# A change to a kernel

A Trainium2 kernel in raw Bass. Each change is traced through the code before it is run; then its result is given, and at the end why.

## The inputs

The reference program's inputs, by name, type and shape:

~~~text
x: float32 [128, 32, 128]
cond_1024: float32 [128, 128]
L0_cond_Wx: float32 [128, 128]
L0_cond_Wh: float32 [128, 128]
L0_cond_b: float32 [128]
L0_ffn_w_gate: float32 [384, 128]
L0_ffn_w_up: float32 [384, 128]
L0_ffn_w_down: float32 [128, 384]
~~~

## The kernel

This version passes the check below. Parts that the changes do not touch are left out, as marked.

~~~python
from contextlib import ExitStack
import concourse.bass as bass
from concourse import mybir
F32 = mybir.dt.float32
F32R = mybir.dt.float32r
ALU = mybir.AluOpType
ACT = mybir.ActivationFunctionType
AX = mybir.AxisListType
P = 128
EXACT = 11
GRID = 2.0 ** -19
GRID_BIAS = 1.5 * 2.0 ** 23 * GRID
COND_SCALE = 8.0
Q4 = 4
RING = 8
TANH_CLAMP = 7.99881172180175781
TANH_SMALL = 0.0004
TANH_NUM = [-2.76076847742355e-16, 2.00018790482477e-13, -8.60467152213735e-11,
            5.12229709037114e-08, 1.48572235717979e-05, 6.37261928875436e-04,
            4.89352455891786e-03]
TANH_DEN = [1.19825839466702e-06, 1.18534705686654e-04, 2.26843463243900e-03,
            4.89352518554385e-03]
ROUND_BIAS = 1.5 * 2.0 ** 23
SETUP_ZEROED = 8
SETUP_DONE = SETUP_ZEROED + 4 + 2 * 7 + 2 * 7 + 2
TAIL_OPS = 9 + 6 * 17 + 24
def exact_steps(nc, x_sb, hsT, ident, x, cond, Wx, Wh, b):
    with ExitStack() as ctx:
        def sb(name, shape, dt=F32):
            return ctx.enter_context(nc.sbuf_tensor(name, shape, dt))
        def psum(name, shape):
            return ctx.enter_context(nc.psum_tensor(name, shape, F32))
        def sem(name):
            return ctx.enter_context(nc.semaphore(name))
        products = [psum(f"products{i}", [P, 2, Q4, P]) for i in range(2)]
# ... lines 36 to 47 left out
        p1 = [sb(f"p1_{i}", [P, 2, Q4, P]) for i in range(2)]
        H = sb("H", [P, RING, 2, P])
        H_moved = sb("H_moved", [P, 2, P])
        A = sb("A", [P, 2, P])
        low = sb("low", [P, 2, P])
        r = sb("r", [P, 2, P])
        shift = [sb(f"shift{i}", [P, 2, P]) for i in range(2)]
        h_now = sb("h_now", [P, P])
        b_rows = sb("b_rows", [P, P])
        hscale = sb("hscale", [P, 1])
        spare = [EXACT + 1]
        def in_spare(shape):
            slots = 1
            for n in shape[1:-1]:
                slots *= n
            v = hsT[:, spare[0]:spare[0] + slots, :]
            spare[0] += slots
            assert spare[0] <= hsT.shape[1]
            if len(shape) == 2:
                return v.rearrange("p a n -> p (a n)")
            if len(shape) == 5:
                return v.rearrange("p (a b c) n -> p a b c n", a=shape[1], b=shape[2])
            return v
        z, zc, sq, small1 = (in_spare([P, P]) for _ in range(4))
        poly, prod, rsum, back = (in_spare([P, 2, P]) for _ in range(4))
        cross = in_spare([P, 2, 2, 2, P])
        sq_split = H[:, 1, :, :].bitcast(F32R)
        poly_split = H[:, 2:4, :, :].bitcast(F32R)
        coef = sb("coef", [P, 7, 2])
        small = sb("small", [P, P])
        w_piece = [H[:, 2 * c:2 * c + 2, :, :].bitcast(F32R).rearrange("p a b h -> p (a b) h") for c in range(2)]
        mask = sb("mask", [P, 32])
        x_in, cond_in, w_in, b_in = sem("x_in"), sem("cond_in"), sem("w_in"), sem("b_in")
        mask_ready = sem("mask_ready")
        setup_done = sem("setup_done")
        act_setup = sem("act_setup")
        split_ready = sem("split_ready")
        x_high = sem("x_high")
        x_low = sem("x_low")
# ... lines 87 to 99 left out
        tanh_op = sem("tanh_op")
        LINKS = P
        BLOCKS = LINKS // RING
        QUADS = LINKS // Q4
        CREDIT = RING
        SHIFTS = BLOCKS + 3
        block = ctx.enter_context(nc.Block())
        @block.sync
        def _(sp):
            sp.dma_start(x_sb[:, :, :], x).then_inc(x_in, 16)
            sp.dma_start(h_now[:, :], cond).then_inc(cond_in, 16)
            for c, W in enumerate((Wx, Wh)):
                for q in range(4):
                    sp.dma_start(p1[c][32 * q:32 * q + 32, 0, :, :],
                                 W.rearrange("(g j) h -> j g h", j=32)).then_inc(w_in, 16)
            sp.dma_start(b_rows[:, :], b.partition_broadcast(P)).then_inc(b_in, 16)
        @block.gpsimd
        def _(pool):
            nc.gpsimd.memset(mask[:, :], 0.0).then_inc(mask_ready, 1)
            nc.gpsimd.memset(ident[:, :], 0.0).then_inc(mask_ready, 1)
# ... lines 120 to 129 left out
            with pool.Fori(0, EXACT) as t:
                pool.wait_ge(x_high, t + 1)
                nc.gpsimd.tensor_tensor(x_now[:, :, :, 32:64], x_sb[:, bass.ds(t, 1), :]
                                        .rearrange("p t (g j) -> p g t j", j=32).broadcast_to([P, 4, 2, 32]),
                                        x_now[:, :, :, 0:32].bitcast(F32), ALU.subtract).then_inc(x_low, 1)
                pool.wait_ge(carried, 2 * CREDIT + t * (2 * LINKS))
                pool.wait_ge(shift_made, t * SHIFTS + 3)
                nc.gpsimd.tensor_tensor(H[:, RING - 1, :, :], shift[0][:, :, :], shift[0][:, :, :],
                                        ALU.add).then_inc(moved, 1)
                with pool.Fori(0, BLOCKS // 2) as i:
                    for half in range(2):
# ... lines 141 to 143 left out
                        nc.gpsimd.tensor_tensor(H_moved[:, :, :], H[:, RING - 1, :, :], shift[1 - half][:, :, :],
                                                ALU.add).then_inc(moved, 1)
                        for m in range(RING):
                            k = i * (2 * RING) + (half * RING + m)
# ... lines 148 to 154 left out
                            nc.gpsimd.tensor_tensor(
                                H[:, m, :, :], H_moved[:, :, :] if m == 0 else H[:, m - 1, :, :],
                                p1[m // Q4][:, :, m % Q4, :], ALU.add).then_inc(grid_sum, 1)
        @block.scalar
        def _(act):
            act.wait_ge(x_in, 16)
            act.wait_ge(setup_done, SETUP_DONE)
            with act.Fori(0, EXACT) as t:
                nc.scalar.copy(x_now[:, :, :, 0:32], x_sb[:, bass.ds(t, 1), :]
                               .rearrange("p t (g j) -> p g t j", j=32).broadcast_to([P, 4, 2, 32])).then_inc(x_high, 1)
                act.wait_ge(transposed, t + 1)
                for c in range(2):
# ... lines 167 to 173 left out
                with act.Fori(0, BLOCKS) as i:
                    for u in range(2):
                        act.wait_ge(p1_ready, t * QUADS + i * 2 + (u + 1))
                        act.wait_ge(grid_sum, t * LINKS + i * RING + (u * Q4 + Q4))
                        nc.scalar.copy(p1[u][:, :, :, :], products[u][:, :, :, :]).then_inc(p1_copied, 1)
            act.wait_ge(transposed, EXACT + 1)
            nc.scalar.copy(hsT[:, EXACT, :], state_T[:, 0:P]).then_inc(state_stored, 1)
        @block.tensor
        def _(pe):
            ones_quad = ones[:, :, :].broadcast_to([P, Q4, P])
            def transpose_state():
                nc.tensor.transpose(state_T[:, 0:P], h_now[:, :], ident[:, :]).then_inc(transposed, 1)
            pe.wait_ge(mask_ready, 7)
            pe.wait_ge(setup_done, SETUP_DONE)
            with pe.Fori(0, EXACT) as t:
                pe.wait_ge(split_ready, t + 1)
                pe.wait_ge(x_low, t + 1)
                for c, split in ((0, x_now), (1, h_split)):
                    for g in range(4):
                        nc.tensor.transpose(split_T[:, c, g, :],
                                            split[:, g, :, :].bitcast(F32).rearrange("p a b -> p (a b)"),
                                            ident[:, :])
                transpose_state()
                for g in range(4):
                    with pe.Fori(0, 4) as i:
                        pe.wait_ge(stationary_ready, t * 2 + 2)
                        for u in range(2):
                            pe.wait_ge(low_done, t * (2 * LINKS) + i * (2 * RING) + 2 * (g * 32 + u * Q4 + Q4))
                            for c in range(2):
                                out = products[u][:, c, :, :]
                                rhs = moving[c][:, g, bass.ds(i * RING + u * Q4, Q4), :]
                                nc.tensor.matmul(out, bias_in[:, :], ones_quad, start=True, stop=False)
                                nc.tensor.matmul(out, st_all[c][:, g, :], rhs, start=False, stop=False)
                                last = nc.tensor.matmul(out, bias_out[:, :], ones_quad, start=False, stop=True)
                            last.then_inc(p1_ready, 1)
                            pe.wait_ge(p1_copied, t * QUADS + i * 2 + (g * 8 + u + 1))
                            for c in range(2):
                                out = products[u][:, c, :, :]
                                rhs = moving[c][:, g, bass.ds(i * RING + u * Q4, Q4), :]
                                for st in (st_hh, st_hl, st_ll):
                                    last = nc.tensor.matmul(out, st[c][:, g, :], rhs, start=False,
                                                            stop=(st is st_ll), skip_group_check=True)
                            last.then_inc(p2_ready, 1)
            pe.wait_ge(split_ready, EXACT + 1)
            pe.wait_ge(state_stored, EXACT)
            transpose_state()
        @block.vector
        def _(dve):
            n_setup = [0]
            def setup(ins):
                n_setup[0] += 1
                ins.then_inc(setup_done, 1)
                dve.wait_ge(setup_done, n_setup[0])
            def f(ap):
                return ap.bitcast(F32)
            for c in range(2):
                for st in (st_hh, st_hl, st_ll):
# ... lines 231 to 243 left out
            for c in range(2):
                w = p1[c][:, 0, :, :]
                setup(nc.vector.tensor_copy(w_piece[c][:, :, :], w))
                for q in (1, 2):
                    s = slice(32 * q, 32 * q + 32)
                    setup(nc.vector.tensor_tensor(w_piece[c][s, :, :], w[s, :, :],
                                                  f(w_piece[c][s, :, :]), ALU.subtract))
                for g in range(4):
                    setup(nc.vector.tensor_tensor(
                        moving[c][:, g, :, :],
                        f(w_piece[c][:, g, :]).rearrange("p (a h) -> p a h", a=1).broadcast_to([P, 32, P]),
                        mask[:, :].rearrange("p (k a) -> p k a", a=1).broadcast_to([P, 32, P]), ALU.mult))
            dve.wait_ge(cond_in, 16)
            setup(nc.vector.tensor_scalar(h_now[:, :], h_now[:, :], 1.0 / COND_SCALE, None, ALU.mult))
            n_op = [0]
            now = [None]
            def op(ins):
                n_op[0] += 1
                ins.then_inc(tanh_op, 1)
                dve.wait_ge(tanh_op, now[0] * TAIL_OPS + n_op[0] if now[0] is not None else n_op[0])
            hv = h_now[:, :].rearrange("p (g a j) -> p g a j", a=1, j=32).broadcast_to([P, 4, 2, 32])
            h_hi, h_lo = h_split[:, :, :, 0:32], h_split[:, :, :, 32:64]
            setup(nc.vector.tensor_copy(h_hi, hv))
            nc.vector.tensor_tensor(h_lo, hv, f(h_hi), ALU.subtract) \
                .then_inc(split_ready, 1)
            assert n_setup[0] == SETUP_DONE
            nc.vector.memset(A[:, :, :], 0.0).then_inc(carried, 2 * CREDIT)
            nc.vector.memset(low[:, :, :], 0.0).then_inc(low_done, 2 * CREDIT)
            nc.vector.memset(r[:, :, :], 0.0).then_inc(grid_sum, CREDIT)
            dve.wait_ge(b_in, 16)
            with dve.Fori(0, EXACT) as t:
                now[0] = t
                n_op[0] = 0
                dve.wait_ge(carried, 2 * CREDIT + t * (2 * LINKS))
                dve.wait_ge(low_done, 2 * CREDIT + t * (2 * LINKS))
                nc.vector.memset(A[:, :, :], 0.0).then_inc(shift_made, 1)
                nc.vector.memset(shift[0][:, :, :], 0.0).then_inc(shift_made, 1)
                nc.vector.memset(shift[1][:, :, :], 0.0).then_inc(shift_made, 1)
                with dve.Fori(0, BLOCKS // 2) as i:
                    for half in range(2):
                        dve.wait_ge(shift_made, t * SHIFTS + i * 2 + (half + 3))
                        dve.wait_ge(carried, 2 * CREDIT + t * (2 * LINKS) + i * (4 * RING) + half * 2 * RING)
                        nc.vector.tensor_tensor(A[:, :, :], A[:, :, :], shift[1 - half][:, :, :],
                                                ALU.subtract).then_inc(shifted, 1)
                        dve.wait_ge(shifted, t * BLOCKS + i * 2 + (half + 1))
                        for m in range(RING):
# ... lines 290 to 292 left out
                            if m == Q4:
                                dve.wait_ge(carried, 2 * CREDIT + t * (2 * LINKS) + k * 2)
                                nc.vector.tensor_scalar(shift[half][:, :, :], A[:, :, :], GRID_BIAS, -GRID_BIAS,
                                                        ALU.add, ALU.add).then_inc(shift_made, 1)
                            for c in range(2):
                                if m:
                                    dve.wait_ge(carried, 2 * CREDIT + t * (2 * LINKS) + k * 2 + (c - 1))
                                nc.vector.tensor_tensor(low[:, c, :], A[:, c, :], products[m // Q4][:, c, m % Q4, :],
                                                        ALU.subtract).then_inc(low_done, 1)
                            dve.wait_ge(grid_sum, CREDIT + t * LINKS + k + 1)
                            for c in range(2):
                                dve.wait_ge(low_done, 2 * CREDIT + t * (2 * LINKS) + k * 2 + (c + 1))
                                nc.vector.tensor_tensor(r[:, c, :], H[:, m, c, :], low[:, c, :],
                                                        ALU.add).then_inc(rounded, 1)
                            for c in range(2):
                                dve.wait_ge(rounded, t * (2 * LINKS) + k * 2 + (c + 1))
                                nc.vector.tensor_tensor(A[:, c, :], r[:, c, :], H[:, m, c, :],
                                                        ALU.subtract).then_inc(carried, 1)
                dve.wait_ge(shift_made, t * SHIFTS + SHIFTS)
                op(nc.vector.tensor_tensor(zc[:, :], r[:, 0, :], b_rows[:, :], ALU.add))
                op(nc.vector.scalar_tensor_tensor(out=z[:, :], in0=r[:, 1, :], scalar=hscale[:, 0:1],
                                                  in1=zc[:, :], op0=ALU.mult, op1=ALU.add))
                op(nc.vector.memset(hscale[:, :], 1.0))
                op(nc.vector.tensor_scalar(zc[:, :], z[:, :], -TANH_CLAMP, TANH_CLAMP, ALU.max, ALU.min))
                op(nc.vector.tensor_tensor(sq[:, :], zc[:, :], zc[:, :], ALU.mult))
                def split(dst_hi, dst_lo, src):
                    op(nc.vector.tensor_copy(dst_hi, src))
                    op(nc.vector.tensor_tensor(dst_lo, src, f(dst_hi), ALU.subtract))
                split(sq_split[:, 0, :], sq_split[:, 1, :], sq[:, :])
                op(nc.vector.memset(poly[:, 0, :], TANH_NUM[0]))
                op(nc.vector.memset(poly[:, 1, :], TANH_DEN[0]))
                sq_b = sq[:, :].rearrange("p (a n) -> p a n", a=1)
                for j in range(1, 7):
                    lanes = 1 if j < 4 else 2
                    shape = [P, lanes, P]
                    v = poly[:, 0:lanes, :]
                    add = coef[:, j, 0:lanes].rearrange("p (a b) -> p a b", b=1).broadcast_to(shape)
                    split(poly_split[:, 0, 0:lanes, :], poly_split[:, 1, 0:lanes, :], v)
                    op(nc.vector.tensor_tensor(prod[:, 0:lanes, :], sq_b.broadcast_to(shape), v, ALU.mult))
                    op(nc.vector.tensor_tensor(rsum[:, 0:lanes, :], prod[:, 0:lanes, :], add, ALU.add))
                    op(nc.vector.tensor_tensor(back[:, 0:lanes, :], rsum[:, 0:lanes, :], add, ALU.subtract))
                    for s in range(2):
                        sp_ = f(sq_split[:, s, :]).rearrange("p (a n) -> p a n", a=1).broadcast_to(shape)
                        for u in range(2):
                            op(nc.vector.tensor_tensor(cross[:, s, u, 0:lanes, :], sp_,
                                                       f(poly_split[:, u, 0:lanes, :]), ALU.mult))
                    rest = cross[:, 0, 0, 0:lanes, :]
                    op(nc.vector.tensor_tensor(rest, rest, back[:, 0:lanes, :], ALU.subtract))
                    for s, u in ((0, 1), (1, 0), (1, 1)):
                        op(nc.vector.tensor_tensor(rest, rest, cross[:, s, u, 0:lanes, :], ALU.add))
                    op(nc.vector.tensor_tensor(back[:, 0:lanes, :], rsum[:, 0:lanes, :],
                                               back[:, 0:lanes, :], ALU.subtract))
                    op(nc.vector.tensor_tensor(back[:, 0:lanes, :], add, back[:, 0:lanes, :], ALU.subtract))
                    op(nc.vector.tensor_tensor(rest, rest, back[:, 0:lanes, :], ALU.add))
                    op(nc.vector.tensor_tensor(v, rsum[:, 0:lanes, :], rest, ALU.add))
                num, den, rcp, q0, rem = poly[:, 0, :], poly[:, 1, :], prod[:, 0, :], prod[:, 1, :], back[:, 0, :]
                op(nc.vector.tensor_tensor(num, zc[:, :], num, ALU.mult))
                op(nc.vector.reciprocal(rcp, den))
                op(nc.vector.tensor_tensor(q0, num, rcp, ALU.mult))
                split(poly_split[:, 0, 0, :], poly_split[:, 1, 0, :], q0)
                split(poly_split[:, 0, 1, :], poly_split[:, 1, 1, :], den)
                first = True
                for s in range(2):
                    for u in range(2):
                        op(nc.vector.tensor_tensor(back[:, 1, :], f(poly_split[:, s, 0, :]),
                                                   f(poly_split[:, u, 1, :]), ALU.mult))
                        op(nc.vector.tensor_tensor(rem, num if first else rem, back[:, 1, :], ALU.subtract))
                        first = False
                op(nc.vector.tensor_tensor(rem, rem, rcp, ALU.mult))
                op(nc.vector.tensor_scalar(small1[:, :], z[:, :], -TANH_SMALL, None, ALU.is_gt))
                op(nc.vector.scalar_tensor_tensor(out=small[:, :], in0=z[:, :], scalar=TANH_SMALL,
                                                  in1=small1[:, :], op0=ALU.is_lt, op1=ALU.mult))
                op(nc.vector.tensor_scalar(small1[:, :], small[:, :], -1.0, 1.0, ALU.mult, ALU.add))
                op(nc.vector.tensor_tensor(z[:, :], z[:, :], small[:, :], ALU.mult))
                op(nc.vector.tensor_tensor(q0, q0, rem, ALU.add))
                op(nc.vector.tensor_tensor(q0, q0, small1[:, :], ALU.mult))
                op(nc.vector.tensor_tensor(h_now[:, :], q0, z[:, :], ALU.add))
                op(nc.vector.tensor_copy(h_hi, hv))
                assert n_op[0] == TAIL_OPS, n_op[0]
                nc.vector.tensor_tensor(h_lo, hv, f(h_hi), ALU.subtract) \
                    .then_inc(split_ready, 1)
def rest(nc, x_sb, hsT, ident, Wx, Wh, b, w_gate, w_up, w_down, out):
    T = 32
    I = w_gate.shape[0]
    M = I // P
    TOK = T * P
    CH = 512
    NCH = TOK // CH
    QMAX = 32767.0
    with ExitStack() as ctx:
        def sb(name, shape, dt=F32):
            return ctx.enter_context(nc.sbuf_tensor(name, shape, dt))
        def psum(name, shape):
            return ctx.enter_context(nc.psum_tensor(name, shape, F32))
        def sem(name):
            return ctx.enter_context(nc.semaphore(name))
        REST = T - EXACT
# ... lines 390 to 431 left out
        XG = (REST + 3) // 4
        tokens = hsT[:, 1:T + 1, :].rearrange("p t n -> p (t n)")
        HS, UP, GATE, GS, O = range(5)
        @block.sync
        def _(sp):
            sp.dma_start(wx[:, :], Wx).then_inc(w_in, 16)
            sp.dma_start(wh[:, :], Wh).then_inc(w_in, 16)
            sp.dma_start(b_col[:, :], b.rearrange("(h a) -> h a", a=1)).then_inc(w_in, 16)
            sp.dma_start(w_raw[:, 0, :, :], w_up.rearrange("(m o) i -> o m i", o=P)).then_inc(wd_in, 16)
            sp.dma_start(w_raw[:, 1, :, :], w_gate.rearrange("(m o) i -> o m i", o=P)).then_inc(wd_in, 16)
            sp.dma_start(w_raw[:, 2, :, :], w_down.rearrange("o (m i) -> o m i", i=P)).then_inc(wd_in, 16)
            for c in range(NCH):
                sp.wait_ge(summed, c + 1)
                sp.dma_start(out[:, 4 * c:4 * c + 4, :], x_sb[:, 4 * c:4 * c + 4, :]).then_inc(stored, 16)
            sp.wait_ge(stored, 16 * NCH)
        @block.tensor
        def _(pe):
            for j in range(XG):
                if j >= 2:
                    pe.wait_ge(turned_out, j - 1)
                for u in range(min(4, REST - 4 * j)):
                    last = nc.tensor.transpose(t_ps[j % 2][:, u * P:(u + 1) * P],
                                               x_sb[:, EXACT + 4 * j + u, :], ident[:, :])
                last.then_inc(turned, 1)
            pe.wait_ge(w_in, 48)
            pe.wait_ge(turned_out, XG)
            with pe.Fori(0, REST) as t:
                pe.wait_ge(state_ready, t + 1)
                nc.tensor.matmul(z_ps[:, 0:P], wx[:, :], xT[:, bass.ds(t, 1), :], start=True, stop=False)
                nc.tensor.matmul(z_ps[:, 0:P], wh[:, :], hsT[:, bass.ds(t + EXACT, 1), :],
                                 start=False, stop=True).then_inc(z_ready, 1)
            pe.wait_ge(w_ready, 1)
            for j in range(3):
                if XG + j >= 2:
                    pe.wait_ge(turned_out, XG + j - 1)
                for m in range(M):
                    last = nc.tensor.transpose(t_ps[(XG + j) % 2][:, m * P:(m + 1) * P],
                                               w_raw[:, j, m, :], ident[:, :])
                last.then_inc(turned, 1)
            pe.wait_ge(turned_out, XG + 3)
            n = 0
            for c in range(NCH):
                pe.wait_ge(h_quantised, c + 1)
                for j in range(2):
                    for m in range(M):
                        if n >= 4:
                            pe.wait_ge(y_copied, n - 3)
                        nc.tensor.matmul(y_ps[n % 4][:, :], wT[:, j, m, :], tokens[:, c * CH:(c + 1) * CH],
                                         start=True, stop=True).then_inc(y_ready, 1)
                        n += 1
            for c in range(NCH):
                pe.wait_ge(o_quantised, c + 1)
                if c >= 4:
                    pe.wait_ge(summed, c - 3)
                for u in range(4):
                    for m in range(M):
# ... lines 488 to 491 left out
        @block.scalar
        def _(act):
            act.wait_ge(w_in, 48)
            nc.scalar.copy(b_use[:, :], b_col[:, :]).then_inc(state_ready, 1)
# ... lines 496 to 513 left out
        @block.gpsimd
        def _(pool):
            for i, n in ((HS, 1), (UP, 2), (GATE, 2), (GS, 2 + M + 1), (O, 2 + M + 2)):
                pool.wait_ge(peak_ready, n)
                nc.gpsimd.partition_all_reduce(peak_all[:, i:i + 1], peak[:, i:i + 1], P,
                                               bass.bass_isa.ReduceOp.absmax).then_inc(peak_shared, 1)
        @block.vector
        def _(dve):
            n_op = [0]
            def op(ins):
                n_op[0] += 1
                ins.then_inc(v_op, 1)
                dve.wait_ge(v_op, n_op[0])
            for j in range(XG):
                dve.wait_ge(turned, j + 1)
# ... lines 529 to 540 left out
            op(nc.vector.tensor_scalar(wb, wb, -8.0, 7.0, ALU.max, ALU.min))
            nc.vector.tensor_tensor(wb, wb, per_w[1], ALU.mult).then_inc(w_ready, 1)
            for j in range(3):
                dve.wait_ge(turned, XG + j + 1)
                nc.vector.tensor_copy(wT[:, j, :, :].rearrange("p m o -> p (m o)"),
                                      t_ps[(XG + j) % 2][:, 0:M * P]).then_inc(turned_out, 1)
            def scales(i, n):
                dve.wait_ge(peak_shared, n)
                op(nc.vector.tensor_scalar(scale[:, i:i + 1], peak_all[:, i:i + 1], 1.0 / QMAX, 1e-12,
                                           ALU.mult, ALU.max))
                op(nc.vector.reciprocal(inv[:, i:i + 1], scale[:, i:i + 1]))
            def quantise(v, i, done=None, by=1):
                op(nc.vector.tensor_scalar(v, v, inv[:, i:i + 1], ROUND_BIAS, ALU.mult, ALU.add))
                last = nc.vector.tensor_scalar(v, v, ROUND_BIAS, scale[:, i:i + 1], ALU.subtract, ALU.mult)
                if done is None:
                    op(last)
                else:
                    last.then_inc(done, by)
            dve.wait_ge(state_ready, REST + 1)
            nc.vector.tensor_reduce(peak[:, HS:HS + 1], tokens, AX.X, ALU.max,
                                    apply_absolute_value=True).then_inc(peak_ready, 1)
            scales(HS, 1)
            for c in range(NCH):
                quantise(tokens[:, c * CH:(c + 1) * CH], HS, h_quantised)
            for n in range(2 * M * NCH):
# ... lines 566 to 569 left out
                nc.vector.tensor_reduce(amax[:, UP + j, at:at + 1], y, AX.X, ALU.max,
                                        apply_absolute_value=True).then_inc(y_peaked, 1)
            dve.wait_ge(y_peaked, 2 * M * NCH)
            op(nc.vector.tensor_reduce(peak[:, UP:UP + 1], amax[:, UP, 0:M * NCH], AX.X, ALU.max))
            nc.vector.tensor_reduce(peak[:, GATE:GATE + 1], amax[:, GATE, 0:M * NCH], AX.X,
                                    ALU.max).then_inc(peak_ready, 1)
            scales(UP, 2)
            scales(GATE, 3)
# ... lines 578 to 580 left out
            for m in range(M):
# ... lines 582 to 588 left out
                nc.vector.tensor_reduce(amax[:, GS, m:m + 1], g, AX.X, ALU.max,
                                        apply_absolute_value=True).then_inc(peak_ready, 1)
            dve.wait_ge(peak_ready, 2 + M)
            nc.vector.tensor_reduce(peak[:, GS:GS + 1], amax[:, GS, 0:M], AX.X, ALU.max).then_inc(peak_ready, 1)
            scales(GS, 4)
            for m in range(M):
                quantise(gate[:, m, :], GS)
                op(nc.vector.tensor_tensor(up[:, m, :], gate[:, m, :], up[:, m, :], ALU.mult))
                op(nc.vector.tensor_reduce(amax[:, O, m:m + 1], up[:, m, :], AX.X, ALU.max,
                                           apply_absolute_value=True))
            nc.vector.tensor_reduce(peak[:, O:O + 1], amax[:, O, 0:M], AX.X, ALU.max).then_inc(peak_ready, 1)
            scales(O, 5)
            for c in range(NCH):
                quantise(up[:, :, c * CH:(c + 1) * CH], O, o_quantised)
            for c in range(NCH):
                dve.wait_ge(down_ready, c + 1)
                xv = x_sb[:, 4 * c:4 * c + 4, :].rearrange("p t d -> p (t d)")
                nc.vector.tensor_tensor(xv, xv, y_ps[c % 4][:, :], ALU.add).then_inc(summed, 1)
def build(nc, x, cond, Wx, Wh, b, w_gate, w_up, w_down, out):
    with ExitStack() as ctx:
        x_sb = ctx.enter_context(nc.sbuf_tensor("x_sb", [P, 32, P], F32))
        hsT = ctx.enter_context(nc.sbuf_tensor("hsT", [P, 33, P], F32))
        ident = ctx.enter_context(nc.sbuf_tensor("ident", [P, P], F32))
        exact_steps(nc, x_sb, hsT, ident, x, cond, Wx, Wh, b)
        rest(nc, x_sb, hsT, ident, Wx, Wh, b, w_gate, w_up, w_down, out)
def kernel(x, cond_1024, L0_cond_Wx, L0_cond_Wh, L0_cond_b, L0_ffn_w_gate, L0_ffn_w_up, L0_ffn_w_down):
    import numpy as np
    import concourse.bacc as bacc
    from concourse.bass_utils import run_bass_kernel_spmd
    nc = bacc.Bacc("TRN2", target_bir_lowering=False, num_devices=1)
    given = dict(x=x, cond=cond_1024, Wx=L0_cond_Wx, Wh=L0_cond_Wh, b=L0_cond_b, w_gate=L0_ffn_w_gate,
                 w_up=L0_ffn_w_up, w_down=L0_ffn_w_down)
    arrays = {f"in_{k}": np.ascontiguousarray(v) for k, v in given.items()}
    ins = [nc.dram_tensor(k, v.shape, F32, kind="ExternalInput").ap() for k, v in arrays.items()]
    out = nc.dram_tensor("out", arrays["in_x"].shape, F32, kind="ExternalOutput").ap()
    build(nc, *ins, out)
    return run_bass_kernel_spmd(nc, [arrays], core_ids=[0]).results[0]["out"]
~~~

## The check

Each version is built for the chip and then run in the instruction-level simulator with its race detector on. The run must end, and the outputs must be finite and agree with the reference within bounds. A version can fail by a data race, a semaphore race, a deadlock, NaN or inf, wrong values, a read of memory that it has not written, or a refusal by the build. The simulator fills memory that was never written with NaN and refuses most reads of bytes that still belong to an earlier tile. The race detector takes semaphore waits and drains, with what follows from them, as order. Queue order serves between TensorE's matmuls and transposes, except in the row-tile case below; on another engine it does not order a compute instruction's write after an earlier compute instruction's read, whatever the distance. It also counts as data races, when nothing orders them, two engines on one PSUM bank and 32-partition quadrant, reads included; two matmuls from different row tiles of one tiling mode into one bank and quadrant; and two Pool instructions in which different Q7 cores both read or both write the same 16 partitions, the cores being counted from each operand's start partition. A wait on an engine's compute instruction covers its earlier compute instructions. Most reads of SBUF or PSUM bytes last written under another tensor's name are refused, padding included.

## Change 1, to the kernel above

~~~diff
--- before.py
+++ after.py
@@ -1,4 +1,6 @@
+import math
 from contextlib import ExitStack
+import numpy as np
 import concourse.bass as bass
 from concourse import mybir
 F32 = mybir.dt.float32
@@ -23,7 +25,13 @@
 ROUND_BIAS = 1.5 * 2.0 ** 23
 SETUP_ZEROED = 8
 SETUP_DONE = SETUP_ZEROED + 4 + 2 * 7 + 2 * 7 + 2
-TAIL_OPS = 9 + 6 * 17 + 24
+HALF = P // 2
+def top_bits(v):
+    m, e = math.frexp(v)
+    return math.ldexp(round(m * 4096), e - 12)
+NUM0 = float(np.float32(TANH_NUM[0]))
+NUM0_PARTS = (top_bits(NUM0), NUM0 - top_bits(NUM0))
+TAIL_PAIRS = 10 + 5 + 2 * 11 + 12 + 2 * 14 + 18
 def exact_steps(nc, x_sb, hsT, ident, x, cond, Wx, Wh, b):
     with ExitStack() as ctx:
         def sb(name, shape, dt=F32):
@@ -54,27 +62,23 @@
         shift = [sb(f"shift{i}", [P, 2, P]) for i in range(2)]
         h_now = sb("h_now", [P, P])
         b_rows = sb("b_rows", [P, P])
-        hscale = sb("hscale", [P, 1])
+        hscale = sb("hscale", [P, 2])
         spare = [EXACT + 1]
         def in_spare(shape):
-            slots = 1
-            for n in shape[1:-1]:
-                slots *= n
-            v = hsT[:, spare[0]:spare[0] + slots, :]
+            slots = math.prod(shape[1:]) // P
+            v = hsT[:, spare[0]:spare[0] + slots, :].rearrange("p a n -> p (a n)")
             spare[0] += slots
             assert spare[0] <= hsT.shape[1]
-            if len(shape) == 2:
-                return v.rearrange("p a n -> p (a n)")
-            if len(shape) == 5:
-                return v.rearrange("p (a b c) n -> p a b c n", a=shape[1], b=shape[2])
-            return v
-        z, zc, sq, small1 = (in_spare([P, P]) for _ in range(4))
-        poly, prod, rsum, back = (in_spare([P, 2, P]) for _ in range(4))
-        cross = in_spare([P, 2, 2, 2, P])
-        sq_split = H[:, 1, :, :].bitcast(F32R)
-        poly_split = H[:, 2:4, :, :].bitcast(F32R)
+            if len(shape) == 4:
+                return v.rearrange("p (a b n) -> p a b n", a=shape[1], b=shape[2])
+            return v.rearrange("p (a b c d n) -> p a b c d n", a=shape[1], b=shape[2], c=shape[3], d=shape[4])
+        sq, small, poly, prod, rsum, back = (in_spare([P, 2, 2, HALF]) for _ in range(6))
+        cross = in_spare([P, 2, 2, 2, 2, HALF])
+        sq_split, poly_split = (H[:, k:k + 2, :, :].bitcast(F32R).rearrange("p a s (l n) -> p a s l n", l=2)
+                                for k in (1, 3))
+        err = H[:, 5, :, :].rearrange("p a (l n) -> p a l n", l=2)
+        z, zc = H[:, 6, 0, :], H[:, 6, 1, :]
         coef = sb("coef", [P, 7, 2])
-        small = sb("small", [P, P])
         w_piece = [H[:, 2 * c:2 * c + 2, :, :].bitcast(F32R).rearrange("p a b h -> p (a b) h") for c in range(2)]
         mask = sb("mask", [P, 32])
         x_in, cond_in, w_in, b_in = sem("x_in"), sem("cond_in"), sem("w_in"), sem("b_in")
@@ -186,7 +190,7 @@
             pe.wait_ge(mask_ready, 7)
             pe.wait_ge(setup_done, SETUP_DONE)
             with pe.Fori(0, EXACT) as t:
-                pe.wait_ge(split_ready, t + 1)
+                pe.wait_ge(split_ready, t * 2 + 2)
                 pe.wait_ge(x_low, t + 1)
                 for c, split in ((0, x_now), (1, h_split)):
                     for g in range(4):
@@ -214,7 +218,7 @@
                                     last = nc.tensor.matmul(out, st[c][:, g, :], rhs, start=False,
                                                             stop=(st is st_ll), skip_group_check=True)
                             last.then_inc(p2_ready, 1)
-            pe.wait_ge(split_ready, EXACT + 1)
+            pe.wait_ge(split_ready, 2 * EXACT + 2)
             pe.wait_ge(state_stored, EXACT)
             transpose_state()
         @block.vector
@@ -257,15 +261,40 @@
             setup(nc.vector.tensor_scalar(h_now[:, :], h_now[:, :], 1.0 / COND_SCALE, None, ALU.mult))
             n_op = [0]
             now = [None]
-            def op(ins):
+            cols = [slice(HALF * c, HALF * c + HALF) for c in range(2)]
+            def op(make, behind=0):
+                for c in range(2):
+                    if n_op[0] > behind:
+                        dve.wait_ge(tanh_op, now[0] * (2 * TAIL_PAIRS) + 2 * (n_op[0] - behind) + (c - 1))
+                    make(c).then_inc(tanh_op, 1)
                 n_op[0] += 1
-                ins.then_inc(tanh_op, 1)
-                dve.wait_ge(tanh_op, now[0] * TAIL_OPS + n_op[0] if now[0] is not None else n_op[0])
+            def twice(v):
+                return v.rearrange("p (a n) -> p a n", a=1).broadcast_to([P, 2, HALF])
+            def parts(v, c, lanes, axis):
+                w = f(v[:, c, :, 0:lanes, :]).rearrange("p s a n -> p s (a n)")
+                w = w.rearrange("p (a s) n -> p a s n", a=1) if axis == 1 else w.rearrange("p s (a n) -> p s a n", a=1)
+                return w.broadcast_to([P, 2, 2, lanes * HALF])
+            def rest_sums(lanes, two_sum=None):
+                total = [cross[:, c, 0, 0, 0:lanes, :] for c in range(2)]
+                sum_in = (lambda v: op(lambda c: nc.vector.tensor_tensor(total[c], total[c], v(c), ALU.add),
+                                       behind=0 if two_sum is None else 1))
+                op(lambda c: nc.vector.tensor_tensor(total[c], total[c], back[:, c, 0:lanes, :], ALU.subtract))
+                if two_sum is not None:
+                    op(lambda c: nc.vector.tensor_tensor(err[:, c, :, :], rsum[:, c, :, :], back[:, c, :, :],
+                                                         ALU.subtract), behind=1)
+                sum_in(lambda c: cross[:, c, 0, 1, 0:lanes, :])
+                if two_sum is not None:
+                    op(lambda c: nc.vector.tensor_tensor(err[:, c, :, :], two_sum, err[:, c, :, :],
+                                                         ALU.subtract), behind=1)
+                sum_in(lambda c: cross[:, c, 1, 0, 0:lanes, :])
+                op(lambda c: nc.vector.tensor_tensor(total[c], total[c], cross[:, c, 1, 1, 0:lanes, :], ALU.add))
+                if two_sum is not None:
+                    op(lambda c: nc.vector.tensor_tensor(total[c], total[c], err[:, c, :, :], ALU.add))
             hv = h_now[:, :].rearrange("p (g a j) -> p g a j", a=1, j=32).broadcast_to([P, 4, 2, 32])
             h_hi, h_lo = h_split[:, :, :, 0:32], h_split[:, :, :, 32:64]
             setup(nc.vector.tensor_copy(h_hi, hv))
             nc.vector.tensor_tensor(h_lo, hv, f(h_hi), ALU.subtract) \
-                .then_inc(split_ready, 1)
+                .then_inc(split_ready, 2)
             assert n_setup[0] == SETUP_DONE
             nc.vector.memset(A[:, :, :], 0.0).then_inc(carried, 2 * CREDIT)
             nc.vector.memset(low[:, :, :], 0.0).then_inc(low_done, 2 * CREDIT)
@@ -309,68 +338,86 @@
                                 nc.vector.tensor_tensor(A[:, c, :], r[:, c, :], H[:, m, c, :],
                                                         ALU.subtract).then_inc(carried, 1)
                 dve.wait_ge(shift_made, t * SHIFTS + SHIFTS)
-                op(nc.vector.tensor_tensor(zc[:, :], r[:, 0, :], b_rows[:, :], ALU.add))
-                op(nc.vector.scalar_tensor_tensor(out=z[:, :], in0=r[:, 1, :], scalar=hscale[:, 0:1],
-                                                  in1=zc[:, :], op0=ALU.mult, op1=ALU.add))
-                op(nc.vector.memset(hscale[:, :], 1.0))
-                op(nc.vector.tensor_scalar(zc[:, :], z[:, :], -TANH_CLAMP, TANH_CLAMP, ALU.max, ALU.min))
-                op(nc.vector.tensor_tensor(sq[:, :], zc[:, :], zc[:, :], ALU.mult))
-                def split(dst_hi, dst_lo, src):
-                    op(nc.vector.tensor_copy(dst_hi, src))
-                    op(nc.vector.tensor_tensor(dst_lo, src, f(dst_hi), ALU.subtract))
-                split(sq_split[:, 0, :], sq_split[:, 1, :], sq[:, :])
-                op(nc.vector.memset(poly[:, 0, :], TANH_NUM[0]))
-                op(nc.vector.memset(poly[:, 1, :], TANH_DEN[0]))
-                sq_b = sq[:, :].rearrange("p (a n) -> p a n", a=1)
-                for j in range(1, 7):
+                n_op[0] = 0
+                op(lambda c: nc.vector.tensor_tensor(zc[:, cols[c]], r[:, 0, cols[c]], b_rows[:, cols[c]], ALU.add))
+                op(lambda c: nc.vector.scalar_tensor_tensor(
+                    out=z[:, cols[c]], in0=r[:, 1, cols[c]], scalar=hscale[:, c:c + 1], in1=zc[:, cols[c]],
+                    op0=ALU.mult, op1=ALU.add))
+                op(lambda c: nc.vector.memset(hscale[:, c:c + 1], 1.0))
+                op(lambda c: nc.vector.tensor_scalar(zc[:, cols[c]], z[:, cols[c]], -TANH_CLAMP, TANH_CLAMP,
+                                                     ALU.max, ALU.min), behind=1)
+                op(lambda c: nc.vector.tensor_tensor(sq[:, c, :, :], twice(zc[:, cols[c]]), twice(zc[:, cols[c]]),
+                                                     ALU.mult))
+                op(lambda c: nc.vector.tensor_copy(sq_split[:, c, 0, :, :], sq[:, c, :, :]))
+                op(lambda c: nc.vector.tensor_scalar(prod[:, c, 0, :], sq[:, c, 0, :], TANH_NUM[0], None, ALU.mult),
+                   behind=1)
+                op(lambda c: nc.vector.tensor_tensor(sq_split[:, c, 1, :, :], sq[:, c, :, :],
+                                                     f(sq_split[:, c, 0, :, :]), ALU.subtract), behind=1)
+                op(lambda c: nc.vector.tensor_scalar(back[:, c, 0, :], prod[:, c, 0, :], TANH_NUM[1], -TANH_NUM[1],
+                                                     ALU.add, ALU.add), behind=1)
+                for u in range(2):
+                    op(lambda c, u=u: nc.vector.tensor_scalar(cross[:, c, :, u, 0, :], f(sq_split[:, c, :, 0, :]),
+                                                              NUM0_PARTS[u], None, ALU.mult), behind=1)
+                rest_sums(1)
+                op(lambda c: nc.vector.scalar_tensor_tensor(out=poly[:, c, 0, :], in0=prod[:, c, 0, :],
+                                                            scalar=TANH_NUM[1], in1=cross[:, c, 0, 0, 0, :],
+                                                            op0=ALU.add, op1=ALU.add))
+                for j in range(2, 7):
                     lanes = 1 if j < 4 else 2
-                    shape = [P, lanes, P]
-                    v = poly[:, 0:lanes, :]
-                    add = coef[:, j, 0:lanes].rearrange("p (a b) -> p a b", b=1).broadcast_to(shape)
-                    split(poly_split[:, 0, 0:lanes, :], poly_split[:, 1, 0:lanes, :], v)
-                    op(nc.vector.tensor_tensor(prod[:, 0:lanes, :], sq_b.broadcast_to(shape), v, ALU.mult))
-                    op(nc.vector.tensor_tensor(rsum[:, 0:lanes, :], prod[:, 0:lanes, :], add, ALU.add))
-                    op(nc.vector.tensor_tensor(back[:, 0:lanes, :], rsum[:, 0:lanes, :], add, ALU.subtract))
-                    for s in range(2):
-                        sp_ = f(sq_split[:, s, :]).rearrange("p (a n) -> p a n", a=1).broadcast_to(shape)
-                        for u in range(2):
-                            op(nc.vector.tensor_tensor(cross[:, s, u, 0:lanes, :], sp_,
-                                                       f(poly_split[:, u, 0:lanes, :]), ALU.mult))
-                    rest = cross[:, 0, 0, 0:lanes, :]
-                    op(nc.vector.tensor_tensor(rest, rest, back[:, 0:lanes, :], ALU.subtract))
-                    for s, u in ((0, 1), (1, 0), (1, 1)):
-                        op(nc.vector.tensor_tensor(rest, rest, cross[:, s, u, 0:lanes, :], ALU.add))
-                    op(nc.vector.tensor_tensor(back[:, 0:lanes, :], rsum[:, 0:lanes, :],
-                                               back[:, 0:lanes, :], ALU.subtract))
-                    op(nc.vector.tensor_tensor(back[:, 0:lanes, :], add, back[:, 0:lanes, :], ALU.subtract))
-                    op(nc.vector.tensor_tensor(rest, rest, back[:, 0:lanes, :], ALU.add))
-                    op(nc.vector.tensor_tensor(v, rsum[:, 0:lanes, :], rest, ALU.add))
-                num, den, rcp, q0, rem = poly[:, 0, :], poly[:, 1, :], prod[:, 0, :], prod[:, 1, :], back[:, 0, :]
-                op(nc.vector.tensor_tensor(num, zc[:, :], num, ALU.mult))
-                op(nc.vector.reciprocal(rcp, den))
-                op(nc.vector.tensor_tensor(q0, num, rcp, ALU.mult))
-                split(poly_split[:, 0, 0, :], poly_split[:, 1, 0, :], q0)
-                split(poly_split[:, 0, 1, :], poly_split[:, 1, 1, :], den)
-                first = True
-                for s in range(2):
-                    for u in range(2):
-                        op(nc.vector.tensor_tensor(back[:, 1, :], f(poly_split[:, s, 0, :]),
-                                                   f(poly_split[:, u, 1, :]), ALU.mult))
-                        op(nc.vector.tensor_tensor(rem, num if first else rem, back[:, 1, :], ALU.subtract))
-                        first = False
-                op(nc.vector.tensor_tensor(rem, rem, rcp, ALU.mult))
-                op(nc.vector.tensor_scalar(small1[:, :], z[:, :], -TANH_SMALL, None, ALU.is_gt))
-                op(nc.vector.scalar_tensor_tensor(out=small[:, :], in0=z[:, :], scalar=TANH_SMALL,
-                                                  in1=small1[:, :], op0=ALU.is_lt, op1=ALU.mult))
-                op(nc.vector.tensor_scalar(small1[:, :], small[:, :], -1.0, 1.0, ALU.mult, ALU.add))
-                op(nc.vector.tensor_tensor(z[:, :], z[:, :], small[:, :], ALU.mult))
-                op(nc.vector.tensor_tensor(q0, q0, rem, ALU.add))
-                op(nc.vector.tensor_tensor(q0, q0, small1[:, :], ALU.mult))
-                op(nc.vector.tensor_tensor(h_now[:, :], q0, z[:, :], ALU.add))
-                op(nc.vector.tensor_copy(h_hi, hv))
-                assert n_op[0] == TAIL_OPS, n_op[0]
-                nc.vector.tensor_tensor(h_lo, hv, f(h_hi), ALU.subtract) \
-                    .then_inc(split_ready, 1)
+                    if j == 4:
+                        op(lambda c: nc.vector.memset(poly[:, c, 1, :], TANH_DEN[0]))
+                    v = [poly[:, c, 0:lanes, :] for c in range(2)]
+                    add = coef[:, j, 0:lanes].rearrange("p (a b) -> p a b", b=1).broadcast_to([P, lanes, HALF])
+                    op(lambda c: nc.vector.tensor_copy(poly_split[:, c, 0, 0:lanes, :], v[c]))
+                    op(lambda c: nc.vector.tensor_tensor(prod[:, c, 0:lanes, :], sq[:, c, 0:lanes, :], v[c],
+                                                         ALU.mult), behind=1)
+                    op(lambda c: nc.vector.tensor_tensor(poly_split[:, c, 1, 0:lanes, :], v[c],
+                                                         f(poly_split[:, c, 0, 0:lanes, :]), ALU.subtract), behind=1)
+                    op(lambda c: nc.vector.tensor_tensor(rsum[:, c, 0:lanes, :], prod[:, c, 0:lanes, :], add,
+                                                         ALU.add), behind=1)
+                    op(lambda c: nc.vector.tensor_tensor(
+                        cross[:, c, :, :, 0:lanes, :].rearrange("p s u a n -> p s u (a n)") if lanes == 2
+                        else cross[:, c, :, :, 0, :],
+                        parts(sq_split, c, lanes, 2), parts(poly_split, c, lanes, 1), ALU.mult), behind=1)
+                    op(lambda c: nc.vector.tensor_tensor(back[:, c, 0:lanes, :], rsum[:, c, 0:lanes, :], add,
+                                                         ALU.subtract), behind=1)
+                    rest_sums(lanes, two_sum=add if j > 4 else None)
+                    op(lambda c: nc.vector.tensor_tensor(v[c], rsum[:, c, 0:lanes, :], cross[:, c, 0, 0, 0:lanes, :],
+                                                         ALU.add))
+                op(lambda c: nc.vector.reciprocal(prod[:, c, 1, :], poly[:, c, 1, :]))
+                op(lambda c: nc.vector.tensor_tensor(prod[:, c, 0, :], zc[:, cols[c]], poly[:, c, 0, :], ALU.mult),
+                   behind=1)
+                op(lambda c: nc.vector.tensor_tensor(poly[:, c, 0, :], prod[:, c, 0, :], prod[:, c, 1, :], ALU.mult))
+                op(lambda c: nc.vector.scalar_tensor_tensor(out=small[:, c, 0, :], in0=z[:, cols[c]], scalar=-1.0,
+                                                            in1=z[:, cols[c]], op0=ALU.mult, op1=ALU.max), behind=1)
+                op(lambda c: nc.vector.tensor_copy(poly_split[:, c, 0, :, :], poly[:, c, :, :]), behind=1)
+                op(lambda c: nc.vector.scalar_tensor_tensor(out=small[:, c, 1, :], in0=small[:, c, 0, :],
+                                                            scalar=TANH_SMALL, in1=z[:, cols[c]],
+                                                            op0=ALU.is_lt, op1=ALU.mult), behind=1)
+                op(lambda c: nc.vector.tensor_tensor(poly_split[:, c, 1, :, :], poly[:, c, :, :],
+                                                     f(poly_split[:, c, 0, :, :]), ALU.subtract), behind=1)
+                op(lambda c: nc.vector.tensor_tensor(
+                    cross[:, c, :, :, 0, :],
+                    f(poly_split[:, c, :, 0, :]).rearrange("p s (u n) -> p s u n", u=1)
+                    .broadcast_to([P, 2, 2, HALF]),
+                    f(poly_split[:, c, :, 1, :]).rearrange("p (s u) n -> p s u n", s=1)
+                    .broadcast_to([P, 2, 2, HALF]), ALU.mult), behind=1)
+                for n, (s, u) in enumerate(((0, 0), (0, 1), (1, 0), (1, 1))):
+                    op(lambda c, n=n, s=s, u=u: nc.vector.tensor_tensor(
+                        back[:, c, 0, :], back[:, c, 0, :] if n else prod[:, c, 0, :], cross[:, c, s, u, 0, :],
+                        ALU.subtract))
+                op(lambda c: nc.vector.tensor_tensor(back[:, c, 0, :], back[:, c, 0, :], prod[:, c, 1, :], ALU.mult))
+                op(lambda c: nc.vector.tensor_tensor(back[:, c, 1, :], poly[:, c, 0, :], back[:, c, 0, :], ALU.add))
+                op(lambda c: nc.vector.scalar_tensor_tensor(out=back[:, c, 1, :], in0=small[:, c, 0, :],
+                                                            scalar=TANH_SMALL, in1=back[:, c, 1, :],
+                                                            op0=ALU.is_ge, op1=ALU.mult))
+                op(lambda c: nc.vector.tensor_tensor(h_now[:, cols[c]], back[:, c, 1, :], small[:, c, 1, :], ALU.add))
+                op(lambda c: nc.vector.tensor_copy(h_hi[:, 2 * c:2 * c + 2], hv[:, 2 * c:2 * c + 2]))
+                assert n_op[0] == TAIL_PAIRS, n_op[0]
+                for c in range(2):
+                    dve.wait_ge(tanh_op, t * (2 * TAIL_PAIRS) + 2 * TAIL_PAIRS + (c - 1))
+                    nc.vector.tensor_tensor(h_lo[:, 2 * c:2 * c + 2], hv[:, 2 * c:2 * c + 2],
+                                            f(h_hi[:, 2 * c:2 * c + 2]), ALU.subtract).then_inc(split_ready, 1)
 def rest(nc, x_sb, hsT, ident, Wx, Wh, b, w_gate, w_up, w_down, out):
     T = 32
     I = w_gate.shape[0]
~~~

### Trace

1. Hunks in order.
 - Imports: `math` and `numpy` are added.
 - Constants: `HALF` = 64, `NUM0_PARTS`, and `TAIL_PAIRS`, which replaces `TAIL_OPS`.
 - Buffers: `hscale` becomes [P, 2]. `in_spare` is rewritten. `sq_split`, `poly_split`, `err`, `z` and `zc` become views of `H` slots 1-2, 3-4, 5 and 6. `small` moves into `hsT`.
 - TensorE: the `split_ready` waits become `t * 2 + 2` and `2 * EXACT + 2`.
 - VectorE helper: `op(make, behind=0)` issues two column halves and waits on `tanh_op` before each. `parts`, `rest_sums` and `twice` are new.
 - VectorE tail: rewritten in halves, with `split_ready` raised once per half.

2. Spare space. Six views of shape [P,2,2,64] take 256/128 = 2 slots each, 12 in all. `cross` takes 2·2·2·2·64/128 = 8. Starting at slot 12 this ends at 32, and `hsT` has 33 slots. The assert holds. The separate `small` tensor goes away, so SBUF use does not grow.

3. Pair count. Before the loop there are 11 ops, `rest_sums(1)` adds 4 and the `poly` op 1, giving 16. For j=2,3 each trip has 6+4+1 = 11, giving 22. For j=4 the memset makes 12. For j=5,6 each trip has 6+7+1 = 14, giving 28. The ending has 8+4+5 = 17. The sum is 95, and 10+5+22+12+28+18 = 95. The assert holds.

4. `split_ready`. The initial `h_lo` raises it by 2, and each step by 1+1. At t=0 TensorE waits for 2, at t=5 for 12, and at the end for 24 = 2 + 2·11. Each `h_lo` half waits on `t * (2 * TAIL_PAIRS) + 2 * TAIL_PAIRS + (c - 1)`, so the `h_hi` copy of that half is complete. No deadlock on this semaphore in the printed lines.

5. Are the new `H` views free when the tail starts? The last link, k=127, waits for `grid_sum` CREDIT + t·128 + 128, so Pool's last read of `H[:, 6]` is done. VectorE's reads of `H[:, 6]` at k=126 raise `carried`. At m=7 the waits for 2·CREDIT + t·256 + 253 and 254 cover both. The tail does not touch `H[:, 7]`, which the k=127 `carried` ops may still be reading. `r` is covered by the `rounded` waits before those ops. In the next step Pool's write of `H[:, RING - 1]` waits for `shift_made`, raised after the tail. Closed for these accesses.

6. `hscale[:, 1:2]` is a new read. Its first write is in lines left out, so nothing is concluded from it. Later writes are `memset(hscale[:, c:c + 1], 1.0)` after the pair that read it.

7. Meaning of `behind`. With n pairs issued, the wait is 2·(n − behind) + (c − 1). With behind=0 it covers the immediately preceding pair, same half. With behind=1 it covers the pair before that one. Every `behind=1` op must therefore not depend on the pair just before it.

8. First part of the tail, by pair number. Pair 4 (clamp, behind=1) waits for pair 2, which wrote `z` and was the last reader of the old `zc`. Pair 7 (`prod`) waits for 5 (`sq`). Pair 8 (`sq_split` low) waits for 6 (high). Pair 9 (`back`) waits for 7. Pair 10 (`cross`, u=0) waits for 8. Pair 11 waits for 9. Pair 12 waits for 11. All sources are covered.

9. Loop, j=2. Pair 17 copies high. Pair 18 `prod` waits for 16. Pair 19 low waits for 17. Pair 20 `rsum` waits for 18. Pair 21 `cross` waits for 19, the low part, because `rsum` stands between. Pair 22 `back` waits for 20. Pair 23 waits for 22. Covered.

10. `rest_sums` with `two_sum` (j=5,6). After total at pair N, `err` at N+1 waits for N−1, which is `back`. The sum at N+2 waits for N. `err` at N+3 waits for N+1. The sum at N+4 waits for N+2. The next two use behind=0. Covered.

11. Values. Is dropping the second error term for j ≤ 4 harmful? `sq` is at most about 64. The j=1 product is about 1.8e-14 against 2.0e-13; for j=4 the denominator product is 7.7e-5 against 1.19e-4, and the numerator's about 3e-6 against 1.5e-5. The added constant is larger, so the dropped error is zero. At j=5 it would not be, and the term stays. No fault.

12. Shapes. `parts` with lanes=2 gives [P,2,2,128], matching `cross` rearranged to [P,2,2,128]; with lanes=1 both are [P,2,2,64]. Three free dims already occur in `x_now`'s `tensor_tensor`. Every operand is SBUF from partition 0. Closed.

13. End of the tail. Pairs 1 to 78 precede it (16+22+12+28). Pair 79 is the reciprocal. Pair 80 is `prod[:, c, 0, :]`, waiting for 78. Pair 81 is `poly[:, c, 0, :]`, waiting for 80. Pair 82 is `small` 0, waiting for 80. Pair 83 is the `poly_split` high copy, waiting for 81. Pair 84 is `small` 1, waiting for 82. Pair 85 writes `poly_split[:, c, 1, :, :]`, waiting for 83. Pair 86 is the `cross` product, with `f(poly_split[:, c, :, 0, :])` and `f(poly_split[:, c, :, 1, :])`, closed by `ALU.mult), behind=1)`.

14. Does pair 86 wait for pair 85? At its issue `n_op[0]` = 85, so the waits at t=0 are 2·84 − 1 = 167 for c=0 and 168 for c=1. Those are pair 84's increments. Pair 85 raises `tanh_op` to 169 and 170. The index `:` over the split axis takes s=0 and s=1, so pair 86 reads the low part that pair 85 wrote. Unlike step 9, no independent pair stands between low and `cross`.

15. Does anything else order it? For c=0 only pair 85's c=1 half lies between write and read; for c=1 only pair 86's c=0 half. Neither is followed by a wait for 169 or 170 before the read; the first such waits belong to pair 87 (171, 172). The Trainium skill's VectorE page says the drain between ops does not make a same-engine read after write safe. It also reports that one intervening op removed the stale read in the measured cases, so the values may well come out right. The check, however, takes semaphore waits and drains as order, and here there is none.

16. Remaining places. Pairs 87 to 95 all use behind=0, and each needs the pair before it. `small` 0, `small` 1 and `prod` are long complete by then. No further fault.

17. Weighing. The one fault is the missing wait between the `poly_split` low write (pair 85) and its read in the division's `cross` product (pair 86), present on every step and schedule. No deadlock, refusal or wrong arithmetic is found in the printed lines. The forecast is a data race on `H[:, 3:5]` through `poly_split`. The doubt left is whether the detector excuses a same-engine read one instruction later.

Verdict before the run: it fails with a data race (chance of passing: 13 in 100).

### Result

The version failed with a data race.

~~~text
RaceCondition: Single-core race (core 0)
READ(H) without proper synchronization with prior op WRITE(H) which is DVE instruction #1018, but this READ is only synchronized with DVE instructions through #1016.
Prior Instruction I-2147 : DVE TensorTensor wait:S[tanh_op]>=R[DVE_tmp_2144] out=[dt.float32r@H_set+896:[[2048, 128], [1, 128]]] in=[dt.float32@hsT_set+2048:[[4224, 128], [1, 128]], dt.float32@H_set+768:[[2048, 128], [1, 128]]] op=AluOpType.subtract  update:S[tanh_op]++1
Current Instruction I-2155 : DVE TensorTensor wait:S[tanh_op]>=R[DVE_tmp_2152] out=[dt.float32@hsT_set+3072:[[4224, 128], [128, 4], [1, 64]]] in=[dt.float32@H_set+768:[[2048, 128], [128, 2], [0, 2], [1, 64]], dt.float32@H_set+832:[[2048, 128], [0, 2], [128, 2], [1, 64]]] op=AluOpType.mult  update:S[tanh_op]++1
~~~

## Trying a fix

Steps 14 and 15 found this. The write of #1018 at H+896 is pair 85's c=0 half of `poly_split[:, c, 1, :, :]`; the read at H+768, writing `cross` at hsT+3072, is pair 86's. Its wait reaches #1016, pair 84's c=0 half. It needs `behind=0`.

~~~diff
--- before.py
+++ after.py
@@ -402,5 +402,5 @@
                     .broadcast_to([P, 2, 2, HALF]),
                     f(poly_split[:, c, :, 1, :]).rearrange("p (s u) n -> p s u n", s=1)
-                    .broadcast_to([P, 2, 2, HALF]), ALU.mult), behind=1)
+                    .broadcast_to([P, 2, 2, HALF]), ALU.mult))
                 for n, (s, u) in enumerate(((0, 0), (0, 1), (1, 0), (1, 1))):
                     op(lambda c, n=n, s=s, u=u: nc.vector.tensor_tensor(
~~~

With `behind=0` pair 86 waits at t=0 for 169 and 170, the increments of pair 85's two halves, so each half reads a finished low part. The pair count stays 95 and every wait asks only for increments already issued, so no deadlock is added. The other `behind=1` operations were recounted and their sources lie at least two pairs back. What remains is a fault in left-out lines, such as the first write of `hscale[:, 1:2]`, or in the values. Chance of passing: 88 in 100.

The patched version passed the check.

The run confirms that with `behind=0` on this product the check finds no race, and that no second fault lay behind it; the patched version was not run on a chip. The patch cures the fault and adds no more order than needed: each half waits for the same half of the low write. It gives up the one-pair slack at this operation and keeps the change's other `behind=1` places. The printed lines show no other place to mend.

## Why change 1 failed

The deciding rule is the check's: on VectorE, waits and drains give order for a read after a write, and adjacency does not. Before the change, `op` raised `tanh_op` and waited for that count after each operation passed to it, so every low part of `sq_split` and `poly_split` was complete before the next operation was issued. `behind=1` drops that protection for the newest pair.

On a chip the outcome is unclear. The Trainium skill's VectorE page says that the drain does not make a same-engine read after write safe, yet reports that one intervening DVE op removed the stale read in the measured cases, and here one half-width op stands between.

The trace in hindsight. The forecast was right, for the right cause. Steps 13 to 15 decided it and hold: the pair count, the wait that stops one pair short, and the absence of any other order. Step 17's doubt, whether the detector excuses a same-engine read one instruction later, is settled: it does not. Step 6 left open the first write of `hscale[:, 1:2]`, in left-out lines; the patched version keeps that read and shows no fault there. Steps 8 to 10 follow sources and, apart from pair 4's write over the old `zc`, do not test writes over earlier reads; the passing run reports no fault there. The trace named no second fault.

To carry over. When per-op waits are relaxed to skip the newest op, list for every relaxed op which earlier op wrote each source, including both indices of a `:` over a split axis, and which earlier ops read or wrote the bytes that it overwrites, and check that none is an op that its wait now skips.
